# A change to a kernel

A Trainium2 kernel in raw Bass. Each change is traced through the code before it is run; then its result is given, and at the end why.

## The inputs

From the reference program:

~~~python
kernel_name = 'mk_dlrm_tower_d1_rec_r8_e086f3'
~~~

The reference program's inputs, by name, type and shape:

~~~text
dense_ctx: float32 [512, 16]
ids: int32 [512, 39]
tbl_0: float32 [125000, 16]
tbl_1: float32 [12500, 16]
tbl_2: float32 [12500, 16]
tbl_3: float32 [12500, 16]
tbl_4: float32 [1000, 16]
tbl_5: float32 [12500, 16]
tbl_6: float32 [1000, 16]
tbl_7: float32 [12500, 16]
tbl_8: float32 [125000, 16]
tbl_9: float32 [1250, 16]
tbl_10: float32 [1000, 16]
tbl_11: float32 [12500, 16]
tbl_12: float32 [1250, 16]
tbl_13: float32 [1250, 16]
tbl_14: float32 [1250, 16]
tbl_15: float32 [125000, 16]
tbl_16: float32 [1250, 16]
tbl_17: float32 [1250, 16]
tbl_18: float32 [1000, 16]
tbl_19: float32 [1250, 16]
tbl_20: float32 [1000, 16]
tbl_21: float32 [12500, 16]
tbl_22: float32 [12500, 16]
tbl_23: float32 [1250, 16]
tbl_24: float32 [1000, 16]
tbl_25: float32 [1250, 16]
tbl_26: float32 [12500, 16]
tbl_27: float32 [1000, 16]
tbl_28: float32 [1000, 16]
tbl_29: float32 [12500, 16]
tbl_30: float32 [12500, 16]
tbl_31: float32 [1250, 16]
tbl_32: float32 [12500, 16]
tbl_33: float32 [1000, 16]
tbl_34: float32 [12500, 16]
tbl_35: float32 [1000, 16]
tbl_36: float32 [12500, 16]
tbl_37: float32 [125000, 16]
tbl_38: float32 [1250, 16]
W_top1: float32 [400, 512]
b_top1: float32 [512]
W_top2: float32 [512, 256]
b_top2: float32 [256]
W_top3: float32 [256, 1]
L0_rec_f0: float32 [1521, 128]
L0_rec_f1: float32 [4992, 128]
L0_rec_f2: float32 [4992, 128]
~~~

## The kernel

This version passes the check below. Parts that the changes do not touch are left out, as marked.

~~~python
from contextlib import ExitStack
import numpy as np
import concourse.bass as bass
from concourse import mybir
BATCH, FIELDS, DIM, CROSS, CONTEXT = 512, 39, 16, 128, 16
HIDDEN1, HIDDEN2 = 512, 256
P = 128
GROUPS = P // FIELDS
GF = GROUPS * FIELDS
SPT = P // DIM
SPS = SPT * GROUPS
TILES = BATCH // SPT
STEPS = -(-TILES // GROUPS)
LAST_TILES = TILES - (STEPS - 1) * GROUPS
SHIFTS = (FIELDS + 1) // 2
PAIR_CHUNKS = -(-SHIFTS // GROUPS)
AGAIN = PAIR_CHUNKS * GROUPS - 1
FCOLS = FIELDS + 1
YF = 4
Y_CHUNKS = -(-FIELDS // YF)
Y_BANKS = 5
W1_PIECES = 6
W1_COLS = FIELDS * CROSS // W1_PIECES
FIRST_CHUNKS = 3
FIRST_GATHERS = -(-SPT // GROUPS)
FIRST_COLS = FIRST_GATHERS * GROUPS * DIM
FIRST_IDS = GROUPS * FIRST_GATHERS
WARM_UP = 23
SHIFTED = (FIELDS + PAIR_CHUNKS - 1) * GROUPS
S_BUFS = (PAIR_CHUNKS + 1) * GROUPS * P // BATCH
W2_FIELDS = 3
MLP_LOADS = 12
W2_WHOLE = 6
W2_EVERY = (FIELDS - W2_WHOLE) // W2_WHOLE
W2_LOADS = [W2_WHOLE // W2_FIELDS, 6, FIELDS // W2_FIELDS]
INIT_V, INIT_G, MULT_V, ADD_V, ADD_G = range(5)
KIND = [INIT_V, INIT_G, MULT_V, ADD_V, ADD_G, MULT_V, ADD_V, ADD_G, MULT_V, ADD_V]
SLOT = {c: i for i, c in enumerate(c for c in range(Y_CHUNKS) if KIND[c] in (ADD_V, ADD_G))}
def chunk_fields(c):
    return min(YF, FIELDS - c * YF)
PRODUCTS = sum(k != MULT_V for k in KIND)
PRODUCTS_TO = [sum(k != MULT_V for k in KIND[:c + 1]) for c in range(Y_CHUNKS)]
V_STEPS = [chunk_fields(c) if KIND[c] == MULT_V else 1 if KIND[c] == ADD_V else 0
           for c in range(Y_CHUNKS)]
V_OPS_TO = [sum(V_STEPS[:c + 1]) for c in range(Y_CHUNKS)]
V_OPS = V_OPS_TO[-1]
G_OPS_TO = [sum(k == ADD_G for k in KIND[:c + 1]) for c in range(Y_CHUNKS)]
G_OPS = G_OPS_TO[-1]
AT_ROWS = 2
AT_MULTIPLY = [2, 3, 5, 8, 11, 14, 17]
AT_SUM = [7, 10, 13, 16, 19, 22, 25]
AT_R0 = 29
AT_ROWS_FIRST = 16
AT_MULTIPLY_FIRST = [20, 21, 22, 23, 24, 25, 26]
AT_SUM_FIRST = [22, 23, 24, 25, 26, 27, 28]
AT_MULTIPLY_SECOND = [5, 6, 8, 10, 12, 14, 17]
AT_SUM_SECOND = [9, 11, 13, 15, 17, 20, 23]
FIRST_ADDS_AT = {5: 4, 8: 7}
TILE_ROWS_AT = {2: 1, 4: 2}
TILE_SPREAD_AT = {2: 1, 11: 2}
TILE_SPREAD_ON_AT = {3: 1, 12: 2}
TILE_PAIRS_AT = {3: 1, 13: 2}
TILE_PAIRS_ON_AT = {4: 1, 14: 2}
TILE_SUMS_AT = {6: 1, 15: 2}
TILE_SUMS_ON_AT = {7: 1, 17: 2}
def multiplies_at(s):
    if isinstance(s, int) and s < 2:
        return AT_MULTIPLY_SECOND if s else AT_MULTIPLY_FIRST
    return AT_MULTIPLY
def rows_at(s):
    return AT_ROWS_FIRST if isinstance(s, int) and s == 0 else AT_ROWS
def is_first(s):
    return isinstance(s, int) and s == 0
def sums_at(s):
    if isinstance(s, int) and s < 2:
        return AT_SUM_SECOND if s else AT_SUM_FIRST
    return AT_SUM
PAIR_BUFS = 3
GATHERS_BEGUN = 4
GATHERS_AT = [(4, 5), (6,), (7,), (0,), (1, 2), (3,)]
FIRST_GATHERS_AT = [
    [[(1, tuple(range(SPT)))], [], [(2, (0, 1, 2, 3))], [(2, (4, 5))], [(2, (6, 7))], []],
    [[(3, (0, 1))], [(3, (2, 3))], [(3, (4, 5))], [(3, (6, 7))], [(4, (0, 1))], [(4, (2, 3))]],
]
AT_FOLD, AT_X2 = 2, 3
AT_S = 8
R1_LATE = 2
def program(nc, ids, offsets, table, identity, spread, w0_upper, w0_lower, w1, w2, dense, wt1,
            wt1_context, bt1, wt2, bt2, wt3, out):
    f32, f32r, i32 = mybir.dt.float32, mybir.dt.float32r, mybir.dt.int32
    ALU, ACT, AX = mybir.AluOpType, mybir.ActivationFunctionType, mybir.AxisListType
    ctx = ExitStack()
    with ctx:
        def sb(name, shape, dtype):
            return ctx.enter_context(nc.sbuf_tensor(name, shape, dtype))
        def ps(name):
            return ctx.enter_context(nc.psum_tensor(name, [P, 512], f32))
        def sem(name):
            return ctx.enter_context(nc.semaphore(name))
        ids_sb = sb("ids_sb", [GF, FIRST_IDS + (STEPS - 1) * SPT], i32)
        rows_sb = sb("rows_sb", [GF, FIRST_IDS + (STEPS - 1) * SPT], i32)
        offsets_sb = sb("offsets_sb", [GF, 1], i32)
        identity_sb = sb("identity_sb", [GF, GF], f32)
        w0 = sb("w0", [GF, PAIR_CHUNKS * CROSS], f32)
        pairs = sb("pairs", [GF, PAIR_BUFS, GROUPS * P], f32)
        w1_hi = sb("w1_hi", [P, FIELDS * CROSS], f32r)
        with ExitStack() as until_layer_2:
            w1_lo = until_layer_2.enter_context(
                nc.sbuf_tensor("w1_lo", [P, FIELDS * CROSS], f32r))
        with ExitStack() as until_w2_rounded:
            w2_raw = until_w2_rounded.enter_context(
                nc.sbuf_tensor("w2_raw", [P, FIELDS * CROSS], f32))
        w2_lo = sb("w2_lo", [P, FIELDS * CROSS], f32r)
        w2_hi = w1_hi
        w2_whole = sb("w2_whole", [P, W2_WHOLE * CROSS], f32)
        wt1_sb = sb("wt1_sb", [P, 3, HIDDEN1], f32)
        wt1_context_raw = sb("wt1_context_raw", [3 * CONTEXT, HIDDEN1], f32)
        wt1_context_parts = sb("wt1_context_parts", [3 * CONTEXT, HIDDEN1], f32r)
        wt2_sb = sb("wt2_sb", [P, HIDDEN1 // P, HIDDEN2], f32)
        wt3_sb = sb("wt3_sb", [P, HIDDEN2 // P], f32)
        bt1_sb = sb("bt1_sb", [P, HIDDEN1 // P], f32)
        bt2_sb = sb("bt2_sb", [P, HIDDEN2 // P], f32)
        dense_raw = sb("dense_raw", [3 * CONTEXT, BATCH], f32)
        dense_parts = sb("dense_parts", [3 * CONTEXT, BATCH], f32r)
        rows_now = sb("rows_now", [GF, 2, SPT], i32)
        gathered = sb("gathered", [GF, 2, P], f32)
        x0_rows = sb("x0_rows", [P, 2, GROUPS, FCOLS], f32)
        x0_diag = sb("x0_diag", [P, 2, GROUPS, SPT * FCOLS], f32)
        x1_hi = sb("x1_hi", [P, 2, GROUPS * P], f32r)
# ... lines 130 to 136 left out
        with ExitStack() as until_rounded:
            S = until_rounded.enter_context(nc.sbuf_tensor("S", [P, FCOLS, BATCH], f32))
# ... lines 139 to 150 left out
        with ExitStack() as early:
            def sb_early(name, shape, dtype):
                return early.enter_context(nc.sbuf_tensor(name, shape, dtype))
# ... lines 154 to 157 left out
        h2 = acc_v
        free, cols = W2_WHOLE, HIDDEN1 // P * HIDDEN2 // BATCH
        wt2_hi, wt2_lo = [s_lo[:, free + i * cols:free + (i + 1) * cols, :].rearrange(
            "p f b -> p (f b)").rearrange("p (k m) -> p k m", m=HIDDEN2) for i in range(2)]
        wt1_hi, wt1_lo = [s_lo[:, free + 2 * cols + i, :] for i in range(2)]
        r2_hi, r2_lo = [s_lo[:, free + 2 * cols + 2 + i, :] for i in range(2)]
        h1_hi, h1_lo = [s_lo[:, free + 2 * cols + 4 + i * HIDDEN1 // P:
                             free + 2 * cols + 4 + (i + 1) * HIDDEN1 // P, :] for i in range(2)]
        LAYER_FIELDS = 2 * cols + 2
        y_sb = y_row[0:1, :]
# ... lines 168 to 172 left out
        scratch = [nc.dram_tensor(f"x0_scratch{i}", [FIELDS + AGAIN, GROUPS * P], f32).ap()
# ... lines 174 to 181 left out
        mlp_loaded = sem("mlp_loaded")
        w2_loaded = [sem(f"w2_loaded{i}") for i in range(len(W2_LOADS) - 1)]
        rows_known = sem("rows_known")
        rows_taken = sem("rows_taken")
# ... lines 186 to 216 left out
        s_hi_ready, s_lo_ready = sem("s_hi_ready"), sem("s_lo_ready")
        w2_hi_ready, w2_lo_ready = sem("w2_hi_ready"), sem("w2_lo_ready")
        s_used = sem("s_used")
        context_rounded, context_ready = sem("context_rounded"), sem("context_ready")
        r2_made = sem("r2_made")
        r2_hi_ready, r2_lo_ready = sem("r2_hi_ready"), sem("r2_lo_ready")
# ... lines 223 to 228 left out
        def loads_to(s):
            return s * 2 * 16 - 16
        def gathers_to(par, pair):
            return (pair + par) * SPT * 16
        def tile_parts(s):
            return s + GROUPS
        def writes_to(par, pair):
            return (pair + par) * 2 * 16
        def pair_rows(c):
            return GF
        def wait(engine, semaphore, value):
            if not isinstance(value, int) or value > 0:
                engine.wait_ge(semaphore, value)
        def y_bank(c):
            return y_ps[c % Y_BANKS]
        def rep_bank(t):
            return (y_ps[0] if t == 0 else s_ps)[0:GF, 0:P]
        def shifted_place(c):
            if c < FIRST_CHUNKS:
                return s_ps[0:GF, (c + 1) * P:(c + 2) * P]
            return rows_ps[0:GF, (c - FIRST_CHUNKS) * P:(c - FIRST_CHUNKS + 1) * P]
        def wait_chunk_used(engine, c, n):
            if KIND[c] == MULT_V:
                wait(engine, v_op, n * V_OPS + V_OPS_TO[c])
            else:
                wait(engine, prod_ready, n * PRODUCTS + PRODUCTS_TO[c])
        def tiles_of(s):
            return LAST_TILES if isinstance(s, int) and s == STEPS - 1 else GROUPS
        def has(s, ahead):
            return not isinstance(s, int) or s + ahead < STEPS
        def run_steps(engine, step, last_pairs=1):
            step(0, 0, 0)
            step(1, 1, 0)
            with engine.Fori(1, STEPS // 2 - last_pairs) as k:
                step(k * 2, 0, k)
                step(k * 2 + 1, 1, k)
            for s in range(STEPS - 2 * last_pairs, STEPS):
                step(s, s % 2, s // 2)
        block = ctx.enter_context(nc.Block())
        @block.sync
        def _(sp):
# ... lines 270 to 273 left out
            sp.dma_start(spread_sb, spread).then_inc(spread_loaded, 16)
            cols = W1_COLS
            for i in range(W1_PIECES):
                if i == 1:
                    sp.wait_ge(first_begun, 1)
                sp.dma_start(w1_raw[:, i * cols:(i + 1) * cols],
                             w1[:, i * cols:(i + 1) * cols]).then_inc(w1_loaded[i], 16)
            def load_later():
                for dst, src in ((wt1_sb[:, :, :], wt1), (wt2_sb[:, :, :], wt2),
                                 (wt3_sb[:, :], wt3), (bt1_sb[:, :], bt1), (bt2_sb[:, :], bt2),
                                 (w2_whole[:, :], w2[:, 0:W2_WHOLE * CROSS])):
                    sp.dma_start(dst, src).then_inc(mlp_loaded, 16)
                for i in range(3):
                    rows = slice(i * CONTEXT, (i + 1) * CONTEXT)
                    sp.dma_start(wt1_context_raw[rows, :], wt1_context).then_inc(mlp_loaded, 16)
                    sp.dma_start(dense_raw[rows, :], dense).then_inc(mlp_loaded, 16)
            def to_scratch_and_back(s, par, pair):
# ... lines 291 to 301 left out
                wait(sp, pairs_ready, (s - 1) * PAIR_CHUNKS)
                first = isinstance(s, int) and s == 1
                repeated = bass.AP(tensor=scratch[par].tensor, offset=0,
                                   ap=[[GROUPS * P, FIELDS], [0, GROUPS], [1, GROUPS * P]])
                sp.dma_start(x0_rep[:, :], repeated).then_inc(
                    x0_first_loaded if first else x0_loaded, 16)
                for begin, end in ((0, FIRST_CHUNKS), (FIRST_CHUNKS, PAIR_CHUNKS)) if first else (
                        (0, PAIR_CHUNKS),):
                    shifted = bass.AP(
                        tensor=scratch[par].tensor, offset=begin * GROUPS * P,
                        ap=[[GROUPS * P, FIELDS], [PAIR_CHUNKS * GROUPS * P, GROUPS],
                            [1, (end - begin) * GROUPS * P]])
                    sp.dma_start(x0_shifted[:, begin * GROUPS * P:end * GROUPS * P], shifted).then_inc(
                        x0_first_loaded if first and begin == 0 else x0_loaded, 16)
            def diag(s, par, pair):
                sp.wait_ge(rows_copied, tile_parts(s))
                sp.sem_inc(sp_waits_over, 1)
                wait(sp, s_made, (s - 1) * GROUPS)
                sp.sem_inc(sp_waits_over, 1)
                for b in range(SPT):
                    rows = slice(b * DIM, (b + 1) * DIM)
                    sp.dma_start(x0_diag[rows, par, :, b * FCOLS:(b + 1) * FCOLS],
                                 x0_rows[rows, par, :, :]).then_inc(diag_loaded[par], 16)
            sp.wait_ge(diag_cleared, 1)
            diag(0, 0, 0)
            to_scratch_and_back(1, 1, 0)
            diag(1, 1, 0)
            to_scratch_and_back(2, 0, 1)
            load_later()
            diag(2, 0, 1)
            to_scratch_and_back(3, 1, 1)
            with sp.Fori(2, STEPS // 2) as k:
                diag(k * 2 - 1, 1, k - 1)
                to_scratch_and_back(k * 2, 0, k)
                diag(k * 2, 0, k)
                to_scratch_and_back(k * 2 + 1, 1, k)
            diag(STEPS - 1, 1, STEPS // 2 - 1)
            sp.wait_ge(y_for_scalar, TILES * PRODUCTS)
            sp.wait_ge(y_for_vector, TILES * (Y_CHUNKS - PRODUCTS))
            for i in range(len(W2_LOADS) - 1):
                cols = slice(W2_LOADS[i] * W2_FIELDS * CROSS, W2_LOADS[i + 1] * W2_FIELDS * CROSS)
                sp.dma_start(w2_raw[:, cols], w2[:, cols]).then_inc(w2_loaded[i], 16)
            sp.wait_ge(y_ready, 1)
            sp.dma_start(out, y_sb[:, :]).then_inc(out_written, 16)
            sp.wait_ge(out_written, 16)
        @block.gpsimd
        def _(gp):
            def take_rows(s, par, pair):
                wait(gp, gather_done[par], gathers_to(par, pair - 1))
                gp.sem_inc(waits_over, 1)
                nc.gpsimd.tensor_copy(
                    rows_now[:, par, :],
                    rows_sb[:, bass.ds(s * SPT + FIRST_IDS - SPT, SPT)]).then_inc(rows_taken, 1)
            def gather(s, par, pair, which):
                gp.wait_ge(rows_taken, s)
                wait(gp, transposed, s - 2)
                wait(gp, scratch_written[par], writes_to(par, pair - 1))
                gp.sem_inc(waits_over, 1)
                for r in which:
                    nc.gpsimd.indirect_dma_start(
                        out=gathered[:, par, r * DIM:(r + 1) * DIM], out_offset=None, in_=table,
                        in_offset=bass.IndirectOffsetOnAxis(ap=rows_now[:, par, r:r + 1], axis=0),
                    ).then_inc(gather_done[par], 16)
            def add(s, par, t, c):
                n, tp = s * GROUPS + t, (par * GROUPS + t) % 2
                width = chunk_fields(c) * CROSS
                gp.wait_ge(prod_ready, n * PRODUCTS + PRODUCTS_TO[c])
                wait(gp, g_op, n * G_OPS + G_OPS_TO[c] - 1)
                nc.gpsimd.tensor_tensor(acc_g[:, tp, 0:width], acc_g[:, tp, 0:width],
                                        prod[:, SLOT[c], 0:width], ALU.add).then_inc(g_op, 1)
            def step(s, par, pair):
                for t in range(tiles_of(s)):
                    for i, c in enumerate(c for c in range(Y_CHUNKS) if KIND[c] == ADD_G):
                        if i < 2:
                            at = t * 2 + i
                            if isinstance(s, int) and s < 2:
                                for of, which in FIRST_GATHERS_AT[s][at]:
                                    if which[0] == 0:
                                        take_rows(of, of % 2, of // 2)
                                    gather(of, of % 2, of // 2, which)
                            elif GATHERS_AT[at][0] >= GATHERS_BEGUN:
                                if has(s, 2):
                                    gather(s + 2, par, pair + 1, GATHERS_AT[at])
                            elif has(s, 3):
                                if GATHERS_AT[at][0] == 0:
                                    take_rows(s + 3, 1 - par, pair + 1 + par)
                                gather(s + 3, 1 - par, pair + 1 + par, GATHERS_AT[at])
                        if not is_first(s) or t > 0:
                            add(s, par, t, c)
            gp.wait_ge(ids_loaded, 32)
            nc.gpsimd.tensor_tensor(rows_sb[:, :], ids_sb[:, :],
                                    offsets_sb[:, :].to_broadcast(
                                        [GF, FIRST_IDS + (STEPS - 1) * SPT]),
                                    ALU.add).then_inc(rows_known, 1)
            gp.wait_ge(rows_known, 1)
            for r in range(FIRST_IDS):
                nc.gpsimd.indirect_dma_start(
                    out=first_gathered[:, r * DIM:(r + 1) * DIM], out_offset=None, in_=table,
                    in_offset=bass.IndirectOffsetOnAxis(ap=rows_sb[:, r:r + 1], axis=0),
                ).then_inc(first_done[r // FIRST_GATHERS], 16)
                if r == FIRST_GATHERS - 1:
                    gp.sem_inc(first_begun, 1)
            run_steps(gp, step, 2)
            for i in range(W2_LOADS[0], FIELDS // W2_FIELDS):
                cols = slice(i * W2_FIELDS * CROSS, (i + 1) * W2_FIELDS * CROSS)
                gp.wait_ge(w2_hi_ready, i - W2_LOADS[0] + 1)
                nc.gpsimd.tensor_tensor(
                    w2_lo[:, cols], w2_raw[:, cols],
                    w2_hi[:, cols], ALU.subtract).then_inc(w2_lo_ready, 1)
        @block.scalar
        def _(act):
            def copy_rows(s, par, pair):
                tiles = tiles_of(s)
                act.wait_ge(transposed, s)
                wait(act, v_op, (s - 1) * GROUPS * V_OPS)
                wait(act, diag_loaded[par], pair * SPT * 16)
                nc.scalar.activation(
                    x0_rows[:, par, 0:tiles, 0:FIELDS],
                    rows_ps[:, 0:GF].rearrange("p (f t) -> p t f", t=GROUPS)[:, 0:tiles, :],
                    ACT.Copy).then_inc(rows_copied, 1)
            def round_x1(s, par):
                width = tiles_of(s) * P
                act.wait_ge(pairs_used, s * PAIR_CHUNKS)
                nc.scalar.activation(x1_hi[:, par, 0:width], x1_ps[:, 0:width],
                                     ACT.Copy).then_inc(x1_hi_ready, 1)
            def copy_rep(t):
                act.wait_ge(x0_spread, t * 3 + (1 if t == 0 else 2))
                wait(act, first_pairs, t * 2)
                nc.scalar.activation(first_rep, rep_bank(t), ACT.Copy).then_inc(rep_ready, 1)
            def copy_tile_rows(t):
                act.wait_ge(transposed_first, t + 1)
                nc.scalar.activation(x0_rows[:, 0, t, 0:FIELDS],
                                     x1_ps[:, GROUPS * P:GROUPS * P + FIELDS],
                                     ACT.Copy).then_inc(rows_copied, 1)
            def round_tile(t):
                act.wait_ge(first_summed, t + 1)
                cols = slice(t * P, (t + 1) * P)
                nc.scalar.activation(x1_hi[:, 0, cols], x1_ps[:, cols],
                                     ACT.Copy).then_inc(x1_hi_ready, 1)
            def copy_s(s, t):
                n = s * GROUPS + t
                act.wait_ge(s_made, n + 1)
                nc.scalar.activation(
                    S[:, :, bass.ds(s * SPS + t * SPT, SPT)],
                    s_ps[:, 0:SPT * FCOLS].rearrange("p (b f) -> p f b", f=FCOLS),
                    ACT.Copy).then_inc(s_copied, 1)
            def multiply(s, par, t, c):
                n, tp = s * GROUPS + t, (par * GROUPS + t) % 2
                act.wait_ge(y_for_scalar, n * PRODUCTS + PRODUCTS_TO[c])
                if KIND[c] in (INIT_V, INIT_G):
                    wait(act, x2_ready, n - 1)
                    into = (acc_v if KIND[c] == INIT_V else acc_g)[:, tp, :]
                else:
                    if KIND[c] == ADD_V:
                        wait(act, v_op, (n - 1) * V_OPS + V_OPS_TO[c])
                    else:
                        wait(act, g_op, (n - 1) * G_OPS + G_OPS_TO[c])
                    into = prod[:, SLOT[c], :]
                for i in range(chunk_fields(c)):
                    f = c * YF + i
                    last = nc.scalar.activation(
                        into[:, i * CROSS:(i + 1) * CROSS],
                        y_bank(c)[:, i * CROSS:(i + 1) * CROSS], ACT.Copy,
                        scale=x0_rows[:, par, t, f:f + 1])
                last.then_inc(prod_ready, 1)
            def step(s, par, pair):
                if not is_first(s):
                    act.wait_ge(rows_copied, tile_parts(s))
                for t in range(tiles_of(s)):
                    if is_first(s):
                        act.wait_ge(rows_copied, t + 1)
                    for c in range(Y_CHUNKS):
                        at = t * Y_CHUNKS + c
                        if KIND[c] != MULT_V:
                            multiply(s, par, t, c)
                        if is_first(s):
                            if at in TILE_ROWS_AT:
                                copy_tile_rows(TILE_ROWS_AT[at])
                            if at in TILE_SPREAD_AT:
                                copy_rep(TILE_SPREAD_AT[at])
                            if at in TILE_SUMS_ON_AT:
                                round_tile(TILE_SUMS_ON_AT[at])
                        if has(s, 1):
                            if at == rows_at(s):
                                copy_rows(s + 1, 1 - par, pair + par)
                            if at == sums_at(s)[-1]:
                                round_x1(s + 1, 1 - par)
                        if c == AT_S:
                            if t > 0:
                                copy_s(s, t - 1)
                            elif not isinstance(s, int) or s > 0:
                                copy_s(s - 1, GROUPS - 1)
            nc.scalar.dma_start(offsets_sb[:, :], offsets).then_inc(ids_loaded, 16)
            def round_w1(i):
                cols = slice(i * W1_COLS, (i + 1) * W1_COLS)
                act.wait_ge(w1_loaded[i], 16)
                nc.scalar.activation(w1_hi[:, cols], w1_raw[:, cols],
                                     ACT.Copy).then_inc(w1_hi_ready, 1)
            round_w1(0)
            copy_rep(0)
            act.wait_ge(ones_set, 1)
            copy_tile_rows(0)
            round_w1(1)
            round_tile(0)
# ... lines 506 to 508 left out
            def round_w2(i):
                cols = slice(i * W2_FIELDS * CROSS, (i + 1) * W2_FIELDS * CROSS)
                if i in W2_LOADS:
                    act.wait_ge(w2_loaded[W2_LOADS.index(i)], 16)
                nc.scalar.activation(w2_hi[:, cols], w2_raw[:, cols],
                                     ACT.Copy).then_inc(w2_hi_ready, 1)
            act.wait_ge(mlp_loaded, MLP_LOADS * 16)
            nc.scalar.activation(wt1_context_parts[:, :], wt1_context_raw[:, :],
# ... lines 517 to 521 left out
            act.wait_ge(s_copied, TILES)
            for f in range(W2_WHOLE, FIELDS):
                i = f - W2_WHOLE
                wait(act, s_used, i - S_BUFS + 1)
                nc.scalar.activation(s_hi[:, i % S_BUFS, :], S[:, f, :],
                                     ACT.Copy).then_inc(s_hi_ready, 1)
                if i == 0:
                    round_w2(W2_LOADS[0])
                if f % W2_FIELDS == 1 and f // W2_FIELDS + 1 < FIELDS // W2_FIELDS:
                    round_w2(f // W2_FIELDS + 1)
            act.wait_ge(mlp_loaded, MLP_LOADS * 16)
            act.wait_ge(s_used, LAYER_FIELDS)
# ... lines 534 to 542 left out
            nc.scalar.activation(h2[:, 0, :], h2_ps[0][:, :], ACT.Relu,
                                 bias=bt2_sb[:, 0:1]).then_inc(h2_ready[0], 1)
        @block.vector
        def _(dve):
            def multiply_pairs(s, par, c):
                width, rows, buf = tiles_of(s) * P, pair_rows(c), c % PAIR_BUFS
                begin = c * GROUPS * P
                shifted = x0_shifted[0:rows, begin:begin + width]
                if isinstance(s, int) and s == 1 and c < FIRST_CHUNKS:
                    dve.wait_ge(x0_first_loaded, 2 * 16)
                else:
                    dve.wait_ge(x0_loaded, loads_to(s))
                if c >= PAIR_BUFS:
                    dve.wait_ge(pairs_used, (s - 1) * PAIR_CHUNKS + c - PAIR_BUFS + 1)
                elif isinstance(s, int) and s == 1:
                    dve.wait_ge(first_summed, GROUPS)
                else:
                    dve.wait_ge(pairs_used, (s - 2) * PAIR_CHUNKS + max(
                        i for i in range(PAIR_CHUNKS) if i % PAIR_BUFS == c) + 1)
                nc.vector.tensor_tensor(pairs[0:rows, buf, 0:width], x0_rep[0:rows, 0:width],
                                        shifted, ALU.mult).then_inc(pairs_ready, 1)
            def expand_tile(t):
                dve.wait_ge(first_done[t], FIRST_GATHERS * 16)
                shape = [GF, FIRST_GATHERS, GROUPS, DIM]
                into = by_tile[:, t * FIRST_COLS:(t + 1) * FIRST_COLS]
                rows = first_gathered[:, t * FIRST_GATHERS * DIM:(t + 1) * FIRST_GATHERS * DIM]
                nc.vector.tensor_tensor(
                    into.rearrange("p (g j d) -> p g j d", g=FIRST_GATHERS, j=GROUPS),
                    rows.rearrange("p (g d) -> p g d", d=DIM).unsqueeze(2).to_broadcast(shape),
                    group_mask.unsqueeze(1).unsqueeze(3).to_broadcast(shape),
                    ALU.mult).then_inc(by_tile_ready, 1)
            def multiply_tile(t, begin, end):
                dve.wait_ge(rep_ready, t + 1)
                dve.wait_ge(x0_spread, t * 3 + (2 if begin == 0 else 3))
                wait(dve, first_summed, t)
                bank = s_ps[0:GF, P:4 * P] if begin == 0 else rows_ps[0:GF, :]
                count = end - begin
                nc.vector.tensor_tensor(
                    pairs_flat[:, begin * P:end * P].rearrange("p (c w) -> p c w", w=P),
                    bank.rearrange("p (c w) -> p c w", w=P),
                    first_rep.unsqueeze(1).to_broadcast([GF, count, P]),
                    ALU.mult).then_inc(first_pairs, 1)
            def rest_of_tile(t):
                cols = slice(t * P, (t + 1) * P)
                dve.wait_ge(x1_hi_ready, t + 1)
                nc.vector.tensor_tensor(x1_lo[:, 0, cols], x1_ps[:, cols], x1_hi[:, 0, cols],
                                        ALU.subtract).then_inc(x1_lo_ready, 1)
            def sum_tile(t):
                nc.vector.tensor_reduce(
                    r0[:, t * SPT:(t + 1) * SPT],
                    x1_ps[:, t * P:(t + 1) * P].rearrange("p (b d) -> p b d", d=DIM),
                    axis=AX.X, op=ALU.add).then_inc(r0_ready, 1)
            def rest_of_x1(s, par):
                width = tiles_of(s) * P
                dve.wait_ge(x1_hi_ready, tile_parts(s))
                nc.vector.tensor_tensor(x1_lo[:, par, 0:width], x1_ps[:, 0:width],
                                        x1_hi[:, par, 0:width], ALU.subtract).then_inc(x1_lo_ready, 1)
            def sum_x1(s, par):
                tiles = tiles_of(s)
                nc.vector.tensor_reduce(
                    r0[:, bass.ds(s * SPS, tiles * SPT)],
                    x1_ps[:, 0:tiles * P].rearrange("p (b d) -> p b d", d=DIM),
                    axis=AX.X, op=ALU.add).then_inc(r0_ready, 1)
            def steps_on(lane, c):
                before = max((i for i in range(c) if V_STEPS[i]), default=None)
                if before is None:
                    return 0
                done = lane + 1 if KIND[before] == MULT_V else 1
                return V_OPS_TO[before] - V_STEPS[before] + done
            def accumulate(s, par, t, c):
                n, tp = s * GROUPS + t, (par * GROUPS + t) % 2
                if KIND[c] == MULT_V:
                    dve.wait_ge(y_for_vector, n * (Y_CHUNKS - PRODUCTS) + c + 1 - PRODUCTS_TO[c])
                    dve.wait_ge(prod_ready, n * PRODUCTS + PRODUCTS_TO[0])
                    for i in range(chunk_fields(c)):
                        f, lane = c * YF + i, acc_v[:, tp, i * CROSS:(i + 1) * CROSS]
                        if steps_on(i, c):
                            dve.wait_ge(v_op, n * V_OPS + steps_on(i, c))
                        nc.vector.scalar_tensor_tensor(
                            lane, y_bank(c)[:, i * CROSS:(i + 1) * CROSS],
                            x0_rows[:, par, t, f:f + 1], lane, ALU.mult, ALU.add).then_inc(v_op, 1)
                else:
                    dve.wait_ge(prod_ready, n * PRODUCTS + PRODUCTS_TO[c])
                    lanes = slice(0, chunk_fields(c) * CROSS)
                    dve.wait_ge(v_op, n * V_OPS + steps_on(chunk_fields(c) - 1, c))
                    nc.vector.tensor_tensor(acc_v[:, tp, lanes], acc_v[:, tp, lanes],
                                            prod[:, SLOT[c], lanes], ALU.add).then_inc(v_op, 1)
            def add_product(c):
                width = chunk_fields(c) * CROSS
                dve.wait_ge(prod_ready, PRODUCTS_TO[c])
                wait(dve, g_op, G_OPS_TO[c] - 1)
                nc.vector.tensor_tensor(acc_g[:, 0, 0:width], acc_g[:, 0, 0:width],
                                        prod[:, SLOT[c], 0:width], ALU.add).then_inc(g_op, 1)
            def merge(n, tp):
                dve.wait_ge(v_op, (n + 1) * V_OPS)
                dve.wait_ge(g_op, (n + 1) * G_OPS)
                nc.vector.tensor_tensor(acc_v[:, tp, :], acc_v[:, tp, :], acc_g[:, tp, :],
                                        ALU.add).then_inc(folded, 1)
            def fold(n, tp):
                dve.wait_ge(folded, n * 2 + 1)
                nc.vector.tensor_tensor(acc_v[:, tp, 0:2 * CROSS], acc_v[:, tp, 0:2 * CROSS],
                                        acc_v[:, tp, 2 * CROSS:4 * CROSS], ALU.add).then_inc(folded, 1)
            def make_x2(n, tp):
                dve.wait_ge(folded, n * 2 + 2)
                wait(dve, s_made, n - 1)
                nc.vector.tensor_tensor(x2[:, tp, :], acc_v[:, tp, 0:CROSS],
                                        acc_v[:, tp, CROSS:2 * CROSS], ALU.add).then_inc(x2_ready, 1)
            def rest_of_w1(i):
                cols = slice(i * W1_COLS, (i + 1) * W1_COLS)
                dve.wait_ge(w1_hi_ready, i + 1)
                nc.vector.tensor_tensor(w1_lo[:, cols], w1_raw[:, cols], w1_hi[:, cols],
                                        ALU.subtract).then_inc(w1_lo_ready, 1)
            def step(s, par, pair):
                if not is_first(s):
                    dve.wait_ge(rows_copied, tile_parts(s))
                for t in range(tiles_of(s)):
                    if is_first(s):
                        dve.wait_ge(rows_copied, t + 1)
                    for c in range(Y_CHUNKS):
                        at = t * Y_CHUNKS + c
                        if KIND[c] in (MULT_V, ADD_V):
                            accumulate(s, par, t, c)
                        if is_first(s):
                            if at in TILE_PAIRS_AT:
                                multiply_tile(TILE_PAIRS_AT[at], 0, FIRST_CHUNKS)
                            if at in TILE_PAIRS_ON_AT:
                                multiply_tile(TILE_PAIRS_ON_AT[at], FIRST_CHUNKS, PAIR_CHUNKS)
                            if at in FIRST_ADDS_AT:
                                add_product(FIRST_ADDS_AT[at])
                            if at in TILE_SUMS_ON_AT:
                                rest_of_tile(TILE_SUMS_ON_AT[at])
                                sum_tile(TILE_SUMS_ON_AT[at])
                        n, before = s * GROUPS + t, (par * GROUPS + t + 1) % 2
                        if c == AT_FOLD and (t or not isinstance(s, int) or s):
                            fold(n - 1, before)
                        if c == AT_X2 and (t or not isinstance(s, int) or s):
                            make_x2(n - 1, before)
                        if has(s, 1):
                            if at in multiplies_at(s):
                                multiply_pairs(s + 1, 1 - par, multiplies_at(s).index(at))
                            if at == sums_at(s)[-1]:
                                rest_of_x1(s + 1, 1 - par)
                            if at == AT_R0:
                                sum_x1(s + 1, 1 - par)
                    merge(n, (par * GROUPS + t) % 2)
            nc.vector.memset(x0_rows[:, :, :, FIELDS:FCOLS], 1.0).then_inc(ones_set, 1)
            nc.vector.memset(x0_diag[:, :, :, :], 0.0).then_inc(diag_cleared, 1)
            dve.wait_ge(w0_loaded, 32)
            nc.vector.tensor_tensor(w0[:, :], w0_raw[0], w0_raw[1], ALU.add).then_inc(w0_ready, 1)
            dve.wait_ge(spread_loaded, 16)
            expand_tile(0)
            rest_of_w1(0)
            multiply_tile(0, 0, FIRST_CHUNKS)
            multiply_tile(0, FIRST_CHUNKS, PAIR_CHUNKS)
            rest_of_tile(0)
            rest_of_w1(1)
            sum_tile(0)
            rest_of_w1(2)
            expand_tile(1)
            for i in range(3, W1_PIECES):
                rest_of_w1(i)
            expand_tile(2)
            run_steps(dve, step)
            fold(TILES - 1, (TILES - 1) % 2)
            make_x2(TILES - 1, (TILES - 1) % 2)
            dve.wait_ge(context_rounded, 2)
            for raw, parts, lo in ((wt1_context_raw, wt1_context_parts, slice(0, CONTEXT)),
                                   (dense_raw, dense_parts, slice(2 * CONTEXT, 3 * CONTEXT))):
                nc.vector.tensor_tensor(parts[lo, :], raw[lo, :], parts[lo, :],
                                        ALU.subtract).then_inc(context_ready, 1)
            for f in range(W2_WHOLE, FIELDS):
                i = f - W2_WHOLE
                dve.wait_ge(s_hi_ready, i + 1)
                nc.vector.tensor_tensor(s_lo[:, f, :], S[:, f, :], s_hi[:, i % S_BUFS, :],
                                        ALU.subtract).then_inc(s_lo_ready, 1)
            dve.wait_ge(wt_hi_ready, 1)
            nc.vector.tensor_tensor(wt2_lo, wt2_sb[:, :, :], wt2_hi,
                                    ALU.subtract).then_inc(wt_lo_ready, 1)
            dve.wait_ge(wt_hi_ready, 2)
            nc.vector.tensor_tensor(wt1_lo, wt1_sb[:, 2, :], wt1_hi,
                                    ALU.subtract).then_inc(wt_lo_ready, 1)
            dve.wait_ge(r2_hi_ready, 1)
            nc.vector.tensor_tensor(r2_lo, r2_ps[:, :], r2_hi,
                                    ALU.subtract).then_inc(r2_lo_ready, 1)
            dve.wait_ge(mlp_loaded, MLP_LOADS * 16)
            for m in range(HIDDEN1 // P):
                dve.wait_ge(h1_hi_ready, m + 1)
                nc.vector.tensor_scalar(h1[:, m, :], h_ps[m][:, :], bt1_sb[:, m:m + 1], 0.0,
                                        ALU.add, ALU.max).then_inc(h1_whole, 1)
                dve.wait_ge(h1_whole, m + 1)
                nc.vector.tensor_tensor(h1_lo[:, m, :], h1[:, m, :], h1_hi[:, m, :],
                                        ALU.subtract).then_inc(h1_lo_ready, 1)
            dve.wait_ge(h2_made, 2)
            nc.vector.tensor_scalar(h2[:, 1, :], h2_ps[1][:, :], bt2_sb[:, 1:2], 0.0,
                                    ALU.add, ALU.max).then_inc(h2_ready[1], 1)
            dve.wait_ge(y_made, 1)
            nc.vector.tensor_copy(y_sb[:, :], s_ps[0:1, :]).then_inc(y_ready, 1)
        @block.tensor
        def _(pe):
            mm = nc.tensor.matmul
            def transpose_rows(s, par, pair):
                pe.wait_ge(gather_done[par], gathers_to(par, pair))
                if isinstance(s, int) and s == 1:
                    pe.wait_ge(first_pairs, GROUPS * 2)
                else:
                    pe.wait_ge(rows_copied, tile_parts(s - 1))
                nc.tensor.transpose(rows_ps[:, 0:GF], gathered[:, par, :],
                                    identity_sb[:, :]).then_inc(transposed, 1)
            def sum_pairs(s, par, c):
                width, rows, i = tiles_of(s) * P, pair_rows(c), (s - 1) * PAIR_CHUNKS + c
                if c == 0:
                    pe.wait_ge(r0_ready, tile_parts(s - 1))
                out, buf = x1_ps[:, 0:width], c % PAIR_BUFS
                w = slice(c * CROSS, (c + 1) * CROSS)
                first, final = c == 0, c == PAIR_CHUNKS - 1
                pe.wait_ge(pairs_ready, i + 1)
                mm(out, w0[0:rows, w], pairs[0:rows, buf, 0:width], start=first,
                   stop=final).then_inc(pairs_used, 1)
            def y_chunk(s, par, t, c):
                n, width = s * GROUPS + t, chunk_fields(c) * CROSS
                if c >= Y_BANKS:
                    wait_chunk_used(pe, c - Y_BANKS, n)
                elif not isinstance(n, int) or n > 0:
                    wait_chunk_used(pe, c + Y_CHUNKS - Y_BANKS, n - 1)
                if isinstance(s, int) and s == 0 and t == 0:
                    pe.wait_ge(w1_lo_ready, -(-(c * YF * CROSS + width) // W1_COLS))
                y = y_bank(c)[:, 0:width]
                w = slice(c * YF * CROSS, c * YF * CROSS + width)
                hi, lo = x1_hi[:, par, t * P:(t + 1) * P], x1_lo[:, par, t * P:(t + 1) * P]
                mm(y, hi, w1_hi[:, w], start=True, stop=False)
                mm(y, hi, w1_lo[:, w], start=False, stop=False)
                mm(y, lo, w1_hi[:, w], start=False, stop=True).then_inc(
                    y_for_vector if KIND[c] == MULT_V else y_for_scalar, 1)
            def make_s(s, par, pair, t):
                n, tp = s * GROUPS + t, (par * GROUPS + t) % 2
                pe.wait_ge(x2_ready, n + 1)
                pe.wait_ge(diag_loaded[par], (pair + 1) * SPT * 16)
                wait(pe, s_copied, n)
                if isinstance(n, int) and n == 0:
                    pe.wait_ge(first_pairs, GROUPS * 2 - 1)
                mm(s_ps[:, 0:SPT * FCOLS], x2[:, tp, :], x0_diag[:, par, t, :],
                   start=True, stop=True).then_inc(s_made, 1)
            def step(s, par, pair):
                if not is_first(s):
                    pe.wait_ge(x1_hi_ready, tile_parts(s))
                    pe.wait_ge(x1_lo_ready, tile_parts(s))
                for t in range(tiles_of(s)):
                    if is_first(s):
                        pe.wait_ge(x1_hi_ready, t + 1)
                        pe.wait_ge(x1_lo_ready, t + 1)
                    for c in range(Y_CHUNKS):
                        at = t * Y_CHUNKS + c
                        y_chunk(s, par, t, c)
                        if is_first(s):
                            if at in TILE_ROWS_AT:
                                tile_rows(TILE_ROWS_AT[at])
                            if at in TILE_SPREAD_AT:
                                repeat_tile(TILE_SPREAD_AT[at])
                                shift_tile(TILE_SPREAD_AT[at], 0, FIRST_CHUNKS)
                            if at in TILE_SPREAD_ON_AT:
                                shift_tile(TILE_SPREAD_ON_AT[at], FIRST_CHUNKS, PAIR_CHUNKS)
                            if at in TILE_SUMS_AT:
                                sum_tile_pairs(TILE_SUMS_AT[at], 0, FIRST_CHUNKS)
                            if at in TILE_SUMS_ON_AT:
                                sum_tile_pairs(TILE_SUMS_ON_AT[at], FIRST_CHUNKS, PAIR_CHUNKS)
                        if has(s, 1):
                            if at == rows_at(s):
                                transpose_rows(s + 1, 1 - par, pair + par)
                            if at in sums_at(s):
                                sum_pairs(s + 1, 1 - par, sums_at(s).index(at))
                        if c == AT_S:
# ... lines 814 to 817 left out
            def tile_cols(t):
                return by_tile[:, t * FIRST_COLS:t * FIRST_COLS + P]
            def tile_rows(t):
                pe.wait_ge(by_tile_ready, t + 1)
                wait(pe, rows_copied, t)
                if t > 0:
                    pe.wait_ge(r0_ready, 1)
                mm(x1_ps[:, GROUPS * P:GROUPS * P + FIELDS], tile_cols(t),
                   repeated_to[:, 0:GF:GROUPS], start=True, stop=True).then_inc(transposed_first, 1)
            def repeat_tile(t):
                if t > 0:
                    pe.wait_ge(first_pairs, t * 2 - 1)
                mm(rep_bank(t), repeated_to, tile_cols(t), start=True,
                   stop=True).then_inc(x0_spread, 1)
            def shift_tile(t, begin, end):
                wait(pe, first_pairs, t * 2 - 1 if begin == 0 else t * 2)
                for c in range(begin, end):
                    last = mm(shifted_place(c), shifted_to[:, c * GROUPS:c * GROUPS + GF],
                              tile_cols(t), start=True, stop=True)
                last.then_inc(x0_spread, 1)
# ... lines 838 to 863 left out
            def units_of(m):
                return slice(m * P, (m + 1) * P)
            def hidden_from_r0(m):
                mm(h_ps[m][:, :], wt1_sb[:, 0, units_of(m)], r0[:, :], start=True, stop=False)
            def hidden_from_r1(m):
                mm(h_ps[m][:, :], wt1_sb[:, 1, units_of(m)], S[:, FIELDS, :], start=False, stop=False)
# ... lines 870 to 884 left out
            for m in range(R1_LATE):
                hidden_from_r1(m)
            for f in range(W2_WHOLE, FIELDS):
                i, w = f - W2_WHOLE, slice(f * CROSS, (f + 1) * CROSS)
                pe.wait_ge(s_lo_ready, i + 1)
                pe.wait_ge(w2_lo_ready, i // W2_FIELDS + 1)
                mm(r2_ps[:, :], w2_hi[:, w], s_hi[:, i % S_BUFS, :], start=i == 0, stop=False)
                mm(r2_ps[:, :], w2_lo[:, w], s_hi[:, i % S_BUFS, :], start=False, stop=False)
                last = mm(r2_ps[:, :], w2_hi[:, w], s_lo[:, f, :],
                          start=False, stop=f == FIELDS - 1)
                last.then_inc(r2_made if f == FIELDS - 1 else s_used, 1)
                if i % W2_EVERY == W2_EVERY - 1:
                    whole = i // W2_EVERY
                    mm(r2_ps[:, :], w2_whole[:, whole * CROSS:(whole + 1) * CROSS], S[:, whole, :],
                       start=False, stop=False)
            for m in range(R1_LATE, HIDDEN1 // P):
                hidden_from_r1(m)
            def hidden_from_r2(m, rest):
                if rest:
                    mm(h_ps[m][:, :], wt1_hi[:, units_of(m)], r2_lo, start=False,
                       stop=True).then_inc(h1_made, 1)
                else:
                    mm(h_ps[m][:, :], wt1_hi[:, units_of(m)], r2_hi, start=False, stop=False)
                    mm(h_ps[m][:, :], wt1_lo[:, units_of(m)], r2_hi, start=False, stop=False)
# ... lines 909 to 936 left out
def pair_layout(w0):
    w0 = w0.reshape(FIELDS, FIELDS, CROSS)
    upper = np.zeros((FIELDS, GROUPS, PAIR_CHUNKS, CROSS), np.float32)
    lower = np.zeros((FIELDS, GROUPS, PAIR_CHUNKS, CROSS), np.float32)
    f = np.arange(FIELDS)
    for s in range(SHIFTS):
        j, c = s // PAIR_CHUNKS, s % PAIR_CHUNKS
        upper[:, j, c] = w0[f, (f + s) % FIELDS]
        if s:
            lower[:, j, c] = w0[(f + s) % FIELDS, f]
    return upper.reshape(GF, -1), lower.reshape(GF, -1)
def kernel(**inputs):
# ... lines 949 to 968 left out
    def by_g(w):
        return w.reshape(FIELDS, CROSS, CROSS).transpose(1, 0, 2)
# ... lines 971 to 991 left out
    args = [nc.dram_tensor(k, v.shape, mybir.dt.from_np(v.dtype), kind="ExternalInput").ap()
            for k, v in arrays.items()]
    out = nc.dram_tensor("out_y", (1, BATCH), mybir.dt.float32, kind="ExternalOutput").ap()
# ... lines 995 to 998 left out
~~~

## The check

Each version is built for the chip and then run in the instruction-level simulator with its race detector on. The run must end, and the outputs must be finite and agree with the reference within bounds. A version can fail by a data race, a semaphore race, a deadlock, NaN or inf, wrong values, a read of memory that it has not written, or a refusal by the build. The simulator fills memory that was never written with NaN and refuses most reads of bytes that still belong to an earlier tile.

## Change 1, to the kernel above

~~~diff
--- before.py
+++ after.py
@@ -30,7 +30,7 @@
 S_BUFS = (PAIR_CHUNKS + 1) * GROUPS * P // BATCH
 W2_FIELDS = 3
 MLP_LOADS = 12
-W2_WHOLE = 6
+W2_WHOLE = 3
 W2_EVERY = (FIELDS - W2_WHOLE) // W2_WHOLE
 W2_LOADS = [W2_WHOLE // W2_FIELDS, 6, FIELDS // W2_FIELDS]
 INIT_V, INIT_G, MULT_V, ADD_V, ADD_G = range(5)
@@ -402,12 +402,6 @@
                 if r == FIRST_GATHERS - 1:
                     gp.sem_inc(first_begun, 1)
             run_steps(gp, step, 2)
-            for i in range(W2_LOADS[0], FIELDS // W2_FIELDS):
-                cols = slice(i * W2_FIELDS * CROSS, (i + 1) * W2_FIELDS * CROSS)
-                gp.wait_ge(w2_hi_ready, i - W2_LOADS[0] + 1)
-                nc.gpsimd.tensor_tensor(
-                    w2_lo[:, cols], w2_raw[:, cols],
-                    w2_hi[:, cols], ALU.subtract).then_inc(w2_lo_ready, 1)
         @block.scalar
         def _(act):
             def copy_rows(s, par, pair):
@@ -710,11 +704,20 @@
                                    (dense_raw, dense_parts, slice(2 * CONTEXT, 3 * CONTEXT))):
                 nc.vector.tensor_tensor(parts[lo, :], raw[lo, :], parts[lo, :],
                                         ALU.subtract).then_inc(context_ready, 1)
+            def rest_of_w2(i):
+                cols = slice(i * W2_FIELDS * CROSS, (i + 1) * W2_FIELDS * CROSS)
+                dve.wait_ge(w2_hi_ready, i - W2_LOADS[0] + 1)
+                nc.vector.tensor_tensor(w2_lo[:, cols], w2_raw[:, cols], w2_hi[:, cols],
+                                        ALU.subtract).then_inc(w2_lo_ready, 1)
             for f in range(W2_WHOLE, FIELDS):
                 i = f - W2_WHOLE
                 dve.wait_ge(s_hi_ready, i + 1)
                 nc.vector.tensor_tensor(s_lo[:, f, :], S[:, f, :], s_hi[:, i % S_BUFS, :],
                                         ALU.subtract).then_inc(s_lo_ready, 1)
+                if i == 0:
+                    rest_of_w2(W2_LOADS[0])
+                if f % W2_FIELDS == 2 and f // W2_FIELDS + 1 < FIELDS // W2_FIELDS:
+                    rest_of_w2(f // W2_FIELDS + 1)
             dve.wait_ge(wt_hi_ready, 1)
             nc.vector.tensor_tensor(wt2_lo, wt2_sb[:, :, :], wt2_hi,
                                     ALU.subtract).then_inc(wt_lo_ready, 1)
~~~

### Trace

1. The diff, hunk by hunk.
 - `W2_WHOLE` 6 → 3 moves `W2_EVERY`, `W2_LOADS`, the width of `w2_whole`, `free` (the places inside `s_lo`), the loops `range(W2_WHOLE, FIELDS)` on three engines, the index `i`, and the waits on `s_hi_ready`, `s_lo_ready`, `s_used`, `w2_hi_ready` and `w2_lo_ready`.
 - The gpsimd loop that made `w2_lo` goes, with its waits on `w2_hi_ready` and its increments of `w2_lo_ready`.
 - The vector block gains `rest_of_w2(i)`, called at `i == 0` and at `f % W2_FIELDS == 2`; it reads `w2_raw` and `w2_hi`, writes `w2_lo` and increments `w2_lo_ready`.

2. Constants. `W2_EVERY` = 36 // 3 = 12, where it was 33 // 6 = 5. `W2_LOADS` = [1, 6, 13]. GROUPS = 3, SHIFTS = 20, PAIR_CHUNKS = 7, so `S_BUFS` = 8·3·128 // 512 = 6. The layer 2 loops run f = 3..38, i = 0..35.

3. Do the loads cover the columns that are read? Sync loads pieces 1..5 on `w2_loaded[0]` and 6..12 on `w2_loaded[1]`, that is, columns 384 to 4992. `w2_whole` gets columns 0 to 384 from `w2[:, 0:W2_WHOLE * CROSS]`. Scalar calls `round_w2(1)` at i = 0, then at f = 4, 7, ..., 34 pieces 2, 3, ..., 12. Pieces 1 and 6 are in `W2_LOADS`, and `.index` gives 0 and 1. Piece 13 is never rounded. All 39 fields have weights; pieces 1 to 12 are behind `act.wait_ge(w2_loaded[W2_LOADS.index(i)], 16)`.

4. Does `rest_of_w2` wait for the right round? Its wait is `i - W2_LOADS[0] + 1` = i. Piece 1 waits for 1, made at f = 3. Piece 2 is called at f = 5 and waits for 2, made by scalar after f = 4. Piece 7 is called at f = 20, waits for 7, made after f = 19. Piece 12 is called at f = 35 and waits for 12, made after f = 34. At f = 38, 13 < 13 is false. That is twelve increments of `w2_lo_ready`.

5. Can vector, scalar and PE hold each other for ever? PE at i waits for `w2_lo_ready` ≥ i // 3 + 1: 1 for f = 3..5, 2 for f = 6..8 (piece 2, issued at vector f = 5), 12 for f = 36..38 (piece 12, at vector f = 35). Vector is ahead of the field that needs the piece, but for piece 1, which it issues at f = 3 itself. Scalar at i waits for `s_used` ≥ i − 5: at i = 6 it needs 1, at i = 35 it needs 30. PE gives 35 in all. For vector f = 20 the round comes after scalar's f = 19, i = 16, which needs 11, that is, PE through i = 10, which needs `w2_lo_ready` 4 (vector f = 11). Every dependency points to a smaller f, so no cycle appears.

6. Is the new vector subtract legal and ordered? Its operands are SBUF, all [P, 384], all starting at partition 0, so they share a quadrant; the same form is used in `rest_of_w1`. `w2_raw` is allocated and released immediately before `w2_lo` of equal size, so the two appear to share bytes. The write is element by element over its own input at the same address; scalar's read of `w2_raw` is behind `w2_hi_ready`, and the DMA is behind scalar's wait. PE reads `w2_lo` only after `w2_lo_ready`. Its vector neighbours, the `s_lo` subtracts, touch other tensors. Gpsimd has no leftover wait on either semaphore.

7. Do the reused places in `s_lo` still fit? `free` = 3, `cols` = 2: `wt2_hi` 3..4, `wt2_lo` 5..6, `wt1_hi` 7, `wt1_lo` 8, `r2_hi` 9, `r2_lo` 10, `h1_hi` 11..14, `h1_lo` 15..18. `act.wait_ge(s_used, LAYER_FIELDS)` with 6 covers i = 0..5, f = 3..8: exactly the weight places. The fields from 9 on hold values derived from r2, so they follow `r2_made`, which is on the matmul of f = 38, after all `s_lo` reads on PE. The skill's TensorE page says matmuls complete in program order, so this is covered. `S[:, 0..2, :]` stays whole and untouched. The declaration of `s_lo` is left out.

8. Where do the whole-precision matmuls fall? The line is `if i % W2_EVERY == W2_EVERY - 1:` with `whole = i // W2_EVERY`. Before, i = 4, 9, 14, 19, 24, 29 gave whole 0..5, all before the last i = 32. Now i = 11 gives whole 0, i = 23 gives whole 1, and i = 35 gives whole 2. But i = 35 is f = 38 = FIELDS − 1, the last trip.

9. The last trip in order on PE: two matmuls into `r2_ps`; then `last` with `stop=f == FIELDS - 1`, i.e. True, and `last.then_inc(r2_made, 1)`; and after it `mm(r2_ps[:, :], w2_whole[:, 256:384], S[:, 2, :], start=False, stop=False)`, with no increment of its own. Does something keep readers off until that matmul lands? `r2_made` is the semaphore announcing r2, and it fires at completion of the matmul before. The Trainium skill's PSUM page says that an increment attached to an engine instruction fires when that instruction completes, so it says nothing about the next one. The bank is therefore still being accumulated into when r2 is declared made.

10. Who reads? Scalar's rounding of r2 is in the partly omitted lines 534 to 542; vector's read is printed: `dve.wait_ge(r2_hi_ready, 1)` then `tensor_tensor(r2_lo, r2_ps[:, :], r2_hi, ALU.subtract)`. The chain to that read runs through scalar's `r2_hi_ready`, itself started by `r2_made`. No printed semaphore is raised by the whole = 2 matmul or by `hidden_from_r1(2)` and `(3)`, which follow it, before `h1_made`, and `h1_made` needs `r2_lo`. So no edge leads from the last accumulation to either read: a PE write and a scalar or vector read of the same bank are unordered. A reader that gets in early also misses field 2's contribution.

11. Does the `stop=True` ahead of another accumulation matter as well? The skill says `last_mm` behaves as 0x0, so on the chip the sum itself would still accumulate; this does not hide the unordered access.

12. Weighing. Loads, counts, places and the moved subtract hold together, and no deadlock precedes layer 2. The fault is the division that now comes out even, 36 = 3·12, placing the last whole matmul behind the signal. The race detector should see the PSUM conflict on `r2_ps` on every schedule; wrong values are the lesser, timing-dependent consequence. The forecast is a data race.

Verdict before the run: it fails with a data race (chance of passing: 4 in 100).

### Result

The version failed with a data race.

~~~text
PsumBankConflict: PSUM bank conflict (core 0): Activation READ(y_ps0) and the earlier PE WRITE(y_ps0) both use PSUM bank 0, partitions 0-31, and nothing orders them: the earlier instruction is PE instruction #2344 and engine Activation is only synchronized with PE instructions through #2343.
Prior Instruction I-4646 :  PE Matmult out=[dt.float32@y_ps0_set:[[512, 128], [1, 512]]] in=[dt.float32@S_set+1024:[[20480, 128], [1, 512]], dt.float32@w2_whole_set+256:[[384, 128], [1, 128]]] start_tensor_calc=False stop_tensor_calc=False tile_size=(128, 128) tile_position=(0, 0) 
Current Instruction I-1948 : ACT Activation wait:S[r2_made]>=1 out=[dt.float32r@s_lo_set+4608:[[20480, 128], [1, 512]]] in=[dt.float32@y_ps0_set:[[512, 128], [1, 512]], 0, 1, 0] func=ActivationFunctionType.Copy  update:S[r2_hi_ready]++1
~~~

## Trying a fix

Steps 8 to 10 found it: PE #2344, reading `S_set+1024` and `w2_whole_set+256`, is `whole` 2 at i = 35, while `r2_made` covers #2343. The repair must issue every whole matmul before the last trip; spacing them by `W2_EVERY` = 35 // 3 = 11 does.

~~~diff
--- before.py
+++ after.py
@@ -32,5 +32,5 @@
 MLP_LOADS = 12
 W2_WHOLE = 3
-W2_EVERY = (FIELDS - W2_WHOLE) // W2_WHOLE
+W2_EVERY = (FIELDS - W2_WHOLE - 1) // W2_WHOLE
 W2_LOADS = [W2_WHOLE // W2_FIELDS, 6, FIELDS // W2_FIELDS]
 INIT_V, INIT_G, MULT_V, ADD_V, ADD_G = range(5)
~~~

The whole matmuls now fall at i = 10, 21 and 32, all three ahead of i = 35, so the matmul that raises `r2_made` is the last write to `r2_ps`. No semaphore count or allocation shown changes. What remains is the part after the first r2 read, which the failing run never reached: the moved places in `s_lo` from slot 9 on and the final values. Step 7's arithmetic supports them, so a pass is likely. Chance of passing: 92 in 100.

The patched version passed the check.

The run confirms that the one-line patch cures the fault in the simulator (not run on a chip), with no order added and no part of the change given up. The waits, the loads and the places in `s_lo` passed together; none was tested alone. "must issue every whole matmul before the last trip" asks too much: inside that trip, ahead of the matmul assigned to `last`, would also do.

## Why change 1 failed

The rule is in the Trainium skill's PSUM page: two engines on one bank and quadrant must be ordered, and an increment fires when its own instruction completes, so it does not cover a later matmul. Before the change the whole matmuls came at i = 4 to 29, ahead of the last trip i = 32. By that page a collision on the chip raises an error, and the colliding reader mostly gets wrong data.

The trace in hindsight. The forecast was right, by the true cause. Steps 8 and 9 decided it, and they hold.

Step 10 took scalar's wait partly from left-out lines; the message settles it with `wait:S[r2_made]>=1`, and `s_lo_set+4608` = 9·512 confirms step 7's place 9 for `r2_hi`. The last sentence of step 5 is too strong: not every dependency points to a smaller f, since vector waits for scalar's `s_hi_ready` of the same f, and PE for vector's `s_lo_ready` of the same f. Within one f these waits run only from scalar to vector to PE, so there is still no cycle. The overlap of `w2_raw` and `w2_lo` in step 6 was inferred from the allocations. Step 11's `stop=True` no longer comes ahead of another accumulation into that group, so no run tested it alone.

To carry over. When a constant that spaces extra matmuls through an accumulation loop changes, compute the trip of the last extra one. If it lands on the final trip, check whether it is issued after the matmul that carries the group's completion increment.
